# A change to a kernel

A Trainium2 kernel in raw Bass. Each change is traced through the code before it is run; then its result is given, and at the end why.

## The inputs

From the reference program:

~~~python
kernel_name = 'mk_flamingo_gated_d2_seqx_r2_f53e9f'
~~~

The reference program's inputs, by name, type and shape:

~~~text
x: float32 [8, 512, 512]
ctx_1024: float32 [8, 120, 512]
mask_BxS2_ik0: int32 [8, 120]
g_xattn: float32 [2]
g_ffn: float32 [2]
L0_xattn_W_q: float32 [512, 512]
L0_xattn_W_k: float32 [512, 512]
L0_xattn_W_v: float32 [512, 512]
L0_xattn_W_o: float32 [512, 512]
L0_ffn_Wc: float32 [512, 32, 4]
L0_ffn_bc: float32 [32, 4]
L0_ffn_W1: float32 [32, 4, 512, 32]
L0_ffn_b1: float32 [32, 4, 32]
L0_ffn_W2: float32 [32, 4, 512, 32]
L0_ffn_b2: float32 [32, 4, 512]
L1_xattn_Wq: float32 [512, 512]
L1_xattn_bq: float32 [512]
L1_xattn_Wk: float32 [512, 512]
L1_xattn_bk: float32 [512]
L1_xattn_Wv: float32 [512, 512]
L1_xattn_bv: float32 [512]
L1_xattn_Wo: float32 [512, 512]
L1_xattn_bo: float32 [512]
L1_ffn_W_r: float32 [512, 512]
L1_ffn_W_k: float32 [512, 512]
L1_ffn_W_v: float32 [512, 512]
L1_ffn_mu_r: float32 [512]
L1_ffn_mu_k: float32 [512]
~~~

## The kernel

This version passes the check below. Parts that the changes do not touch are left out, as marked.

~~~python
from collections import namedtuple
from contextlib import ExitStack
import concourse.bass as bass
import numpy as np
from concourse import mybir
ALU = mybir.AluOpType
ACT = mybir.ActivationFunctionType
AX = mybir.AxisListType
F32 = mybir.dt.float32
F32R = mybir.dt.float32r
I32 = mybir.dt.int32
P = 128
B, T, D = 8, 512, 512
S2 = 120
H, DK = 16, 32
C = D // P
NT = T // P
HJ = P // DK
ES, EF, G = 128, 32, 32
NG = B * T // G
GB = T // G
GT = P // G
NTILE = B * NT
EJ = P // EF
EK = ES // EJ
# ... lines 26 to 64 left out
Front = namedtuple("Front", "cleared front_written written groups_read spare_banks banks")
# ... lines 66 to 76 left out
    def over(self, name, shape, other, dt=F32):
# ... lines 78 to 110 left out
def keys_and_values(nc, sb, sem, bank, ctx_t, weights, biases, mask, mask_t, x, kh_d, kl_d, v_d, norms_d, following):
    N = B * S2
    HALF = N // 2
    NB, NK, NV, NX = 4, 3, 4, 2
# ... lines 115 to 148 left out
    KEPT, MEANS, FILLS, RENEW = {7: (0, 1), 8: (2, 3)}, {9: (0, 1), 11: (2, 3)}, {12: 0, 13: 1, 14: 2, 15: 3}, 23
# ... lines 150 to 284 left out
    def vector(dve):
# ... lines 286 to 326 left out
        for n, (lay, kind, u) in enumerate(units):
# ... lines 328 to 333 left out
            src = own_bank(n)
            following.begin_dve(dve, 2 * n)
            if kind == "k":
# ... lines 337 to 339 left out
                if lay:
                    dve.scalar_tensor_tensor(out=kl[:, k, :], in0=src[:, 0:HALF], scalar=bk[:, u // 2:u // 2 + 1],
                                             in1=f(kh[:, k, :]), op0=ALU.add, op1=ALU.subtract).then_inc(k_lo, 1)
                else:
                    dve.tensor_tensor(kl[:, k, :], src[:, 0:HALF], f(kh[:, k, :]), ALU.subtract).then_inc(k_lo, 1)
# ... lines 345 to 355 left out
            if n in MEANS:
# ... lines 357 to 359 left out
                of = slice(MEANS[n][0], MEANS[n][-1] + 1)
                steps.link(dve.tensor_tensor(mean[:, of], mean[:, of],
# ... lines 362 to 383 left out
    def tensor(pe):
# ... lines 385 to 387 left out
        for n, (lay, kind, u) in enumerate(units):
# ... lines 389 to 391 left out
            if n >= NB:
                was, of, k = units[n - NB]
                pe.wait_ge(v_done if of == "v" else k_lo, 8 * was + k + 1)
# ... lines 395 to 424 left out
class Tiles:
    def __init__(self, nc, before, rooms):
        self.nc, self.rooms, self.places = nc, rooms, {}
        self.before = {name: at for place in before for name, at in place.at.items()}
# ... lines 429 to 431 left out
    def __call__(self, name, shape, dt=F32):
        for of, (skip, size), names in self.rooms:
            if name in names.split():
                if (of, skip) not in self.places:
                    start = self.before[of] + skip
                    self.places[of, skip] = Place(self.nc, start, start + size)
                return self.places[of, skip](name, shape, dt)
    def over(self, name, shape, other, dt=F32):
        return self.nc.alloc_sbuf_tensor_at(name, shape, dt, offset=self.at[other])
class Uses:
    def __init__(self, before, turn, last, after=(), first=None):
        self.before, self.turn, self.last, self.after = before, turn, last, after
        self.first = turn if first is None else first
    def n(self, i, kind, k):
        known = i is None or isinstance(i, int)
# ... lines 447 to 457 left out
def attention(nc, lay, io, early, late, sem, eight, after, front=None, turned_place=None):
    route, merge = lay == 0, lay == 1
    if route:
        S = Uses(["score"], ["score"] * 3 + ["bc"] + ["max"] * C + ["score"], ["score"] * 3 + ["bc"])
# ... lines 462 to 467 left out
        S = Uses(["score"], ["score"] * 3 + ["ln1", "bc"] + ["max"] * C + ["score"],
                 ["score"] * 3 + ["bc"])
# ... lines 470 to 480 left out
    shapes = dict(
# ... lines 482 to 489 left out
        wcl=([P, C, ES], F32R), bcol=([P, 1], F32), tie=([P, G], F32), lg=([P, T], F32), gmax=([P, GB], F32),
        perm=([P, T], F32), chosen=([P, NT, ES], F32), bq=([P, C], F32), bo=([P, D], F32), b2h=([ES, D], F32R), b2s=([ES, D], F32),
        b2l=([ES, D], F32R), rp=([ES, NT, GT, D], F32), permb=([ES, T], F32R), sums=([S2, H, DK], F32),
# ... lines 493 to 503 left out
    else:
        allot(early, "wqh wql xth xtl rp xn permb b2h b2l bo x qh ql pvs woh wol pr ath atl kbd kl mpick vals pick bc b2s mx "
# ... lines 506 to 518 left out
        raw_c = early.over(n_("raw_c"), [P, C, ES], n_("wcl"))
        sums = pick
    else:
        bq, bo, b2h, b2l, b2s, rp, permb, sums = (tile[n] for n in "bq bo b2h b2l b2s rp permb sums".split())
        b2 = early.over(n_("b2"), [ES, D], n_("b2l"))
    blank = xr[:, 0, :] if route else late.over(n_("blank"), [P, C * P], n_("bc"))[:, :]
    picks = blank[:, 0:C * S2].rearrange("p (c s) -> p c s", c=C)
    xn_0 = None if route else late.over(n_("xn_0"), [P, NT, D], n_("ql"))
    names = ("s0", "s1", "s2", "s3", "v", "w", "t", "m")
    bank = dict(zip(names, eight))
    full, free = {k: sem(n_("full_" + k)) for k in names}, {k: sem(n_("free_" + k)) for k in names}
    x_in, x_st = sem(n_("x_in")), sem(n_("x_st"))
    k_in, kbd_in, v_in = sem(n_("k_in")), sem(n_("kbd_in")), sem(n_("v_in"))
    w_in = [sem(n_(f"w_in{i}")) for i in range(3)]
    c_in = sem(n_("c_in"))
    w_hi, w_lo = [sem(n_(f"w_hi{i}")) for i in range(2)], [sem(n_(f"w_lo{i}")) for i in range(2)]
    const = sem(n_("const"))
    e_hi, e_lo, gated = sem(n_("e_hi")), sem(n_("e_lo")), sem(n_("gated"))
    ve_done, rstd_done = sem(n_("ve_done")), sem(n_("rstd_done"))
    xt_hi, q_hi, a_hi, a_lo = (sem(n_(s)) for s in ("xt_hi", "q_hi", "a_hi", "a_lo"))
    dchain, fchain = sem(n_("dchain")), sem(n_("fchain"))
    normed, step = sem(n_("normed")), sem(n_("step"))
    if route:
        xr_in, xn_st, perm_st, chosen_st = (sem(n_(s)) for s in ("xr_in", "xn_st", "perm_st", "chosen_st"))
        centred, scaled, xt_lo = sem(n_("centred")), sem(n_("scaled")), sem(n_("xt_lo"))
        permed, yt_hi = sem(n_("permed")), sem(n_("yt_hi"))
        x_first = [sem(n_(f"x_first{j}")) for j in range(XS - 1)]
        nve_done, nrstd_done, norm_st, nchain = (sem(n_(s)) for s in ("nve_done", "nrstd_done", "norm_st", "nchain"))
    else:
        bo_in = sem(n_("bo_in"))
        bo_gated, bo_added, sums_done = sem(n_("bo_gated")), sem(n_("bo_added")), sem(n_("sums_done"))
        rp_in, permb_in = [sem(n_(f"rp_in{t}")) for t in range(NT)], sem(n_("permb_in"))
        b2_in, rp_biased = sem(n_("b2_in")), sem(n_("rp_biased"))
    last_turn = lambda i: isinstance(i, int) and i == B - 1
    first_turn = lambda i: isinstance(i, int) and i == 0
    next_to_last = lambda i: isinstance(i, int) and i == B - 2
    prior = lambda i: None if first_turn(i) else i - 1
    ahead_by = lambda i, n: not isinstance(i, int) or i < B - n
    def turns(eng, turn, last=1, begin=2 if route else 1):
        for i in range(begin):
            turn(i)
        with eng.Fori(begin, B - last) as i:
            turn(i)
        for i in range(B - last, B):
            turn(i)
    quarter = lambda a, q: a[:, :, q * TQ:(q + 1) * TQ]
    rows = lambda w: w.rearrange("(c p) n -> p c n", p=P)
    tokens = lambda a: a.rearrange("(t p) d -> p t d", p=P)
    def load_x(sp, j, sem_=x_in):
        sp.dma_start(xs[:, place_of(j)], tokens(io["x"][j])).then_inc(sem_, 16)
    def load_turned(sp, j):
        sp.dma_start(xr[:, :, :], rows(io["x_t"][j])).then_inc(xr_in, 16)
        sp.dma_start(mr[:, :], io["norms"][j].rearrange("p a t -> (p a t)").partition_broadcast(P)).then_inc(xr_in, 16)
    def load_keys(sp, j):
        cols = bass.ds(j * S2, S2)
        src = io["kh"].rearrange("(c j p) s -> j p c s", p=DK, j=HJ)
        for a in range(HJ):
            sp.dma_start(f(kbd[a * DK:(a + 1) * DK, :, a * S2:(a + 1) * S2]), src[a][:, :, cols])\
              .then_inc(kbd_in, 16)
        sp.dma_start(f(kl[:, :, :]), rows(io["kl"])[:, :, cols]).then_inc(k_in, 16)
# ... lines 579 to 587 stand in the diff
        sp.dma_start(raw_q[:, :, :], rows(io["wq"])).then_inc(w_in[0], 16)
    def load_output_weight(sp):
        sp.dma_start(raw_o[:, :, :], rows(io["wo"])).then_inc(w_in[1], 16)
    def load_gates(sp):
        sp.dma_start(gate[:, 0:1], io["gate"].partition_broadcast(P)).then_inc(c_in, 16)
        sp.dma_start(gate[:, 1:2], io["gate_before"].partition_broadcast(P)).then_inc(c_in, 16)
    def load_weights(sp):
        load_query_weight(sp)
        sp.dma_start(raw_c[:, :, :], rows(io["wc"])).then_inc(w_in[2], 16)
        load_gates(sp)
        sp.dma_start(bcol[:, :], io["bc"].rearrange("(p a) -> p a", a=1)).then_inc(c_in, 16)
        sp.dma_start(tie[:, :], io["tie"].partition_broadcast(P)).then_inc(c_in, 16)
    def load_first(sp):
        sp.wait_ge(const, 3)
        load_turned(sp, 0)
    def load_first_keys(sp):
        load_keys(sp, 0)
        load_v(sp, 0)
    def load_second(sp):
        sp.wait_ge(xt_lo, C)
        load_turned(sp, 1)
        load_x(sp, 3, x_first[3])
    def spread_rows(pool, steps, q):
        rows_of = blank.rearrange("p (g j i) -> p g j i", g=C, j=HJ)
        for d in range(2):
            steps.link(pool.affine_select(out=rows_of, in_=rows_of, compare_op=ALU.not_equal, fill=1.0,
                                          base=-DK * q - d, pattern=[[-2 * HJ, C], [-2, HJ], [0, DK]],
                                          channel_multiplier=1))
    def row_of_head(pool, steps):
        steps.link(pool.memset(pick[:, :, :], 0.0))
        for d in range(2):
            steps.link(pool.affine_select(out=pick[:, :, :], in_=pick[:, :, :], compare_op=ALU.not_equal, fill=1.0,
                                          base=-d, pattern=[[-2, H], [1, DK]], channel_multiplier=0))
        pool.drain().then_inc(const, 1)
    def constants(pool, n):
        steps = Steps(pool, fchain, CONST_STEPS[n][0] if n in CONST_STEPS else 0)
        if n == 0:
            steps.link(pool.memset(ident[:, :], 0.0))
            steps.link(pool.affine_select(out=ident[:, :], in_=ident[:, :], compare_op=ALU.not_equal, fill=1.0,
                                          base=0, pattern=[[-1, P]], channel_multiplier=1))
            steps.link(pool.memset(mhalf[:, :], -0.5))
            steps.link(pool.memset(mx[:, :, :, :], 0.0))
            pool.drain().then_inc(const, 1)
            steps.link(pool.memset(f(kbd[:, :, :]), 0.0))
            pool.drain().then_inc(const, 1)
            if route:
                steps.link(pool.memset(blank, 0.0))
        if n in (2, 5):
            for q in range(0, 2) if n == 2 else range(2, 4):
                spread_rows(pool, steps, q)
        if n == 8:
            steps.link(pool.tensor_copy(bc[:, :, :], blank.rearrange("p (g n) -> p g n", g=C)))
            steps.link(pool.memset(picks, 0.0))
            for j in range(HJ):
                steps.link(pool.affine_select(out=picks, in_=picks, compare_op=ALU.not_equal, fill=1.0,
                                              base=-DK * j, pattern=[[-1, C], [0, S2]], channel_multiplier=1))
            steps.link(pool.tensor_copy(mpick[:, :, :], picks))
            pool.drain().then_inc(const, 1)
        if n == 11:
            row_of_head(pool, steps)
        assert steps.n == (CONST_STEPS[n][1] - (merge and n == 0) if n in CONST_STEPS else 0)
    def spread_tables(pool):
# ... lines 650 to 660 left out
        front.groups_read(pool, 3)
# ... lines 662 to 669 left out
            act.activation(wch[:, :, :], raw_c[:, :, :], ACT.Copy).then_inc(e_hi, 1)
    def query_weights_low(dve):
        low_parts(dve, 0)
        dve.wait_ge(e_hi, 1)
        dve.tensor_tensor(wcl[:, :, :], raw_c[:, :, :], f(wch[:, :, :]), ALU.subtract).then_inc(e_lo, 1)
    def output_weights_high(act):
        act.wait_ge(w_in[1], 16)
        for c in range(C):
            act.activation(woh[:, c], raw_o[:, c], ACT.Copy).then_inc(w_hi[1], 1)
    def low_parts(eng, i):
        hi, lo, raw = ((wqh, wql, raw_q), (woh, wol, raw_o))[i]
        for c in range(C):
            eng.wait_ge(w_hi[i], c + 1)
            eng.tensor_tensor(lo[:, c], raw[:, c], f(hi[:, c]), ALU.subtract).then_inc(w_lo[i], 1)
    def first_norm(pool, j, cs):
        by_token = mr[:, :].rearrange("q (p a t) -> q a t p", a=2, t=NT)
        mean, rstd_ = by_token[:, 0], by_token[:, 1]
        of = lambda c: xr[:, c].rearrange("q (t p) -> q t p", p=P)
        for c in cs:
            pool.wait_ge(xr_in, 32 * (j + 1))
            pool.tensor_tensor(of(c), of(c), mean, ALU.subtract).then_inc(centred, 1)
        for c in cs:
            pool.wait_ge(centred, C * j + c + 1)
            pool.tensor_tensor(of(c), of(c), rstd_, ALU.mult).then_inc(scaled, 1)
    def first_norm_high(act, j, cs=range(C)):
        for c in cs:
            act.wait_ge(scaled, C * j + c + 1)
            act.activation(xth[:, c], xr[:, c], ACT.Copy).then_inc(xt_hi, 1)
    def first_norm_low(dve, j, cs=range(C)):
        for c in cs:
            dve.wait_ge(xt_hi, C * j + c + 1)
            dve.tensor_tensor(xtl[:, c], xr[:, c], f(xth[:, c]), ALU.subtract).then_inc(xt_lo, 1)
    def max_bank(i, r, t):
        if i is None:
            k, uses = MT[t % 2]
            return k, uses.n(None, "max", 2 * r + t // 2)
        return f"s{t}", S.n(i, "max", r)
    def turned(i, c):
        if i is not None:
            return f"s{c}", S.n(i, "ln1", 0)
        return FOUR[c][0], FOUR[c][1].n(None, "ln1", 0)
    def load_behind(sp, u):
        if u is None:
            sp.wait_ge(front.cleared, 1)
            load_x(sp, 0)
        if u == 5:
            load_perm(sp, 0)
            sp.dma_start(b2[:, :], io["b2"]).then_inc(w_in[2], 16)
            load_gates(sp)
            sp.dma_start(bq[:, :], io["bq"]).then_inc(c_in, 16)
        if u == FRONT_U:
            front.front_written(sp)
            for t in range(NT):
                load_experts(sp, 0, t)
            load_query_weight(sp)
        if u == FRONT_U + 2:
            sp.wait_ge(const, 2)
            load_keys(sp, 0)
            sp.dma_start(bo[:, :], io["bo"].partition_broadcast(P)).then_inc(bo_in, 16)
        if u == EK - 1:
            for k, uses in TW:
                sp.wait_ge(full[k], uses.n(None, "merge", 1) + 1)
            load_perm(sp, 1)
            for t in range(NT):
                load_experts(sp, 1, t)
        if u == 24:
            load_x(sp, 1)
        if u == 28:
            load_v(sp, 0)
    FRONT_U = EK // 4 + 1
    def sync(sp):
        if route:
            for j in range(3):
                load_x(sp, j, x_first[j])
        else:
            for q in range(4):
                front.written(sp, q)
            load_output_weight(sp)
            front.groups_read(sp, 3)
            sp.dma_start(b2s[:, :], io["b2"]).then_inc(b2_in, 16)
        def store_normed(i):
            sp.dma_start(io["xn_out"][:, :, bass.ds((i - 1) * NT, NT), :].rearrange("c p t d -> p c t d"),
                         xn[:, :, :, :]).then_inc(xn_st, 16)
        def store_perm(i):
            sp.wait_ge(permed, i)
            sp.dma_start(io["perm"][:, bass.ds((i - 1) * T, T)], perm[:, :]).then_inc(perm_st, 16)
        def store_chosen(i):
            sp.wait_ge(free["t"], TB.n(i, "chosen", 0) + 1)
            sp.dma_start(io["chosen"][:, bass.ds((i - 1) * NT, NT)], chosen[:, :, :]).then_inc(chosen_st, 16)
        def turn(i):
            last, tail = last_turn(i), route and not first_turn(i)
            ahead = not last and not (isinstance(i, int) and i == B - 2)
            if route and last:
                for k, uses in WV:
                    sp.wait_ge(full[k], uses.n(B - 2, "q", 1) + 1)
                sp.wait_ge(xn_st, 16 * (B - 2))
                sp.wait_ge(chosen_st, 16 * (B - 2))
                sp.wait_ge(x_st, 16 * (B - 3))
                after[0].load_ahead(sp, 0)
            if merge and next_to_last(i):
                sp.wait_ge(full["t"], TB.n(i, "merge", 0) + 1)
                after[0].load_x(sp, 0)
            if merge and last:
                for k, uses in WV:
                    sp.wait_ge(full[k], uses.n(B - 2, "q", 1) + 1)
                sp.wait_ge(x_st, 16 * (B - 2))
                after[0].load_constants(sp)
                after[0].load_weight(sp, 0)
                sp.wait_ge(full["v"], V.n(i, "pv", 3) + 1)
                after[0].load_weight(sp, 1)
                after[0].load_x(sp, 1)
                sp.wait_ge(full["s3"], S.n(i, "bc", 0) + 1)
                after[0].load_weight(sp, 2)
            if tail:
                sp.wait_ge(normed, NT * i)
                store_normed(i)
            if route and ahead:
                sp.wait_ge(xt_lo, C * (i + 2))
                if tail:
                    sp.sem_inc(step, 1)
                    sp.wait_ge(norm_st, 16 * i)
                    sp.sem_inc(step, 1)
                load_turned(sp, i + 2)
            if merge and ahead:
                for k, uses in TW:
                    sp.wait_ge(full[k], uses.n(i, "merge", 1) + 1)
# ... lines 796 to 845 left out
    def gpsimd(pool):
# ... lines 847 to 858 left out
        def add_experts_bias(j, ts):
            if isinstance(j, int) and j == 2 and 0 in ts:
                pool.wait_ge(b2_in, 16)
            for t in ts:
                pool.wait_ge(rp_in[t], 16 * GT * (j + 1))
                for a in range(GT):
                    pool.tensor_tensor(rp[:, t, a], rp[:, t, a], b2s[:, :], ALU.add).then_inc(rp_biased, 1)
# ... lines 866 to 869 left out
        if merge:
            power(0)
            front.groups_read(pool, 2)
# ... lines 873 to 915 left out
    def scalar(act, step_of=None):
        def turned_high(i, cs):
            for c in cs:
                k, use = turned(i, c)
# ... lines 920 to 935 left out
        def choices_out(i):
            at_once = isinstance(i, int) and i >= B - 1
            act.wait_ge(full["t"], TB.n(i, "chosen", 0) + 1)
            if not at_once and not (isinstance(i, int) and i == 1):
# ... lines 940 to 959 left out
        def turn(i):
# ... lines 961 to 1001 left out
            if merge and first_turn(i):
                for of in (2, 3):
                    front.written(act, of)
# ... lines 1005 to 1026 left out
        def behind(act, p):
            if p == 20:
                act.wait_ge(front.cleared, 1)
# ... lines 1030 to 1055 left out
    def vector(dve, step_of=None):
# ... lines 1057 to 1060 left out
        def variance(steps, count, ins):
# ... lines 1062 to 1066 left out
            if not (isinstance(count, int) and count == 0):
# ... lines 1068 to 1091 left out
        def apply(x, count, to=xn):
            if route and not (isinstance(count, int) and count == 0):
                dve.wait_ge(xn_st, 16 * count)
            dve.wait_ge(rstd_done, count + 1)
            for t in range(NT):
                if route:
                    out, of = to[:, :, t, :], x[:, t, :].rearrange("p (c d) -> p c d", c=C)
                else:
                    out, of = to[:, t, :], x[:, t, :]
                dve.tensor_scalar(out, of, mv[:, t, 0:1], rstd[:, t:t + 1],
# ... lines 1102 to 1112 left out
        def turned_low(i, j, cs):
            for c in cs:
                k, _ = turned(i, c)
# ... lines 1116 to 1123 left out
        def queries(j, ms):
            for m in ms:
                k = WV[m % 2][0]
                dve.wait_ge(q_hi, C * j + m + 1)
                src, dst = bank[k][:, :], ql[:, m]
                if merge:
                    ins = dve.scalar_tensor_tensor(out=dst, in0=src, scalar=bq[:, m:m + 1], in1=f(qh[:, m]),
                                                   op0=ALU.add, op1=ALU.subtract)
                else:
                    ins = dve.tensor_tensor(dst, src, f(qh[:, m]), ALU.subtract)
# ... lines 1134 to 1155 left out
        def behind(dve, p):
            if p == 20:
                dve.wait_ge(front.cleared, 1)
# ... lines 1159 to 1180 left out
            if p == 2 * EK - 1:
# ... lines 1182 to 1186 left out
        def choose(steps, i):
            dve.wait_ge(full["t"], TB.n(i, "logits", 0) + 1)
            grouped = lambda a: a.rearrange("p (n t) -> p n t", t=G)
            dve.scalar_tensor_tensor(out=grouped(lg[:, :]), in0=grouped(bank["t"][:, :]),
                                     scalar=bcol[:, 0:1],
                                     in1=tie[:, :].unsqueeze(1).broadcast_to([P, GB, G]),
# ... lines 1193 to 1195 left out
            if not (isinstance(i, int) and i == 1):
                dve.wait_ge(perm_st, 16 * (i - 1))
            dve.tensor_tensor(grouped(perm[:, :]), grouped(lg[:, :]),
                              gmax[:, :].unsqueeze(2).broadcast_to([P, GB, G]), ALU.is_equal)\
# ... lines 1200 to 1202 left out
        def turn(i):
# ... lines 1204 to 1217 left out
            elif not last:
# ... lines 1219 to 1221 left out
                if first_turn(i):
                    for q in (2, 3):
                        front.written(dve, q)
# ... lines 1225 to 1295 left out
    def tensor(pe, banks_read=None, step_of=None):
        def first_norm(i, cs):
            pe.wait_ge(normed, NT * (1 if i is None else i + 2))
            for c in cs:
                k, use = turned(i, c)
                pe.wait_ge(free[k], use)
                src = xn_0 if i is None else xn
                for t in range(NT):
                    last = pe.transpose(bank[k][:, t * P:(t + 1) * P], src[:, t, c * P:(c + 1) * P],
# ... lines 1305 to 1314 left out
        def first_ready(i):
            def ready(c):
                if route:
                    pe.wait_ge(xt_lo, C * (0 if i is None else i + 1) + c + 1)
                else:
                    k, use = turned(i, c)
# ... lines 1321 to 1364 left out
        def merge_tile(i, j, t):
# ... lines 1366 to 1371 left out
            if biased:
                pe.wait_ge(rp_biased, GT * (NT * (i - 1) + t + 1))
            else:
                pe.matmul(out[:, :], permb[:, cols], b2h[:, :], start=True, stop=False, skip_group_check=True)
                pe.matmul(out[:, :], permb[:, cols], b2l[:, :], start=False, stop=False, skip_group_check=True)
                pe.wait_ge(rp_in[t], 16 * GT * (j + 1))
            for a in range(GT):
                col = t * P + a * G
                last = pe.matmul(out[a * G:(a + 1) * G, :], f(permb[:, col:col + G]), rp[:, t, a, :],
                                 start=biased, stop=True, skip_group_check=True)
            last.then_inc(full[k], 1)
        def behind(pe, p):
            if p == 20:
                pe.wait_ge(front.cleared, 1)
            if p == MERGE_AT:
                pe.wait_ge(e_lo, 1)
                front.spare_banks(pe)
# ... lines 1389 to 1405 left out
            if p == 2 * EK - 1:
                pe.wait_ge(const, 4)
                front.banks(pe)
# ... lines 1409 to 1589 left out
def experts(nc, sb, sem, eight, io, behind):
    XQ = NTILE // 4
    WG, WE = EK // 4, 4 * EJ
    SETS, TS = NTILE // 4, 4
    RB, RO, KS, RW = 6, 4, 8, 4
    NQ = NG // 4
    EARLY = 2
    EW, GS = ES // WG, NG // SETS
# ... lines 1598 to 1602 left out
    gt = sb["late"]("e_gt", [P, WG, WG, EW, GS])
    w2_rest = sb["late"]("e_w2", [P, 4 * KS * D + 8])
    xc = [sb["late"]("e_xc0", [P, NTILE, P]), sb["tables"]("e_xc1", [P, NTILE, P])]
    w1, b1 = sb["late"]("e_w1", [P, RW, WE, EF]), sb["late"]("e_b1", [P, EK])
    inner = sb["tables"]("e_inner", [P, EK, NG])
    chosen = sb["weights"]("e_chosen", [P, NTILE, ES])
    ring = [x[:, :, :].rearrange("p n d -> p (n d)").rearrange("p (q e d) -> p q e d", e=EJ, d=D) for x in (chosen, xc[1])]
    by_step = lambda a: a.rearrange("p (k d) -> p k d", d=D)
    turned = lambda c: c % 2 == 1
    w2 = [by_step(xc[0][:, :, :].rearrange("p n d -> p (n d)"))] + \
        [by_step(w2_rest[:, g * KS * D:(g + 1) * KS * D]) for g in range(3)]
    gbank, hbank = [eight[i] for i in (0, 1, 2, 3, 4, 7)], [eight[i] for i in (5, 6)]
# ... lines 1615 to 1629 left out
    def slot(u):
        return ring[u % RO // 2][:, u % 2]
    def round_of(u):
        if u < EK // 4:
            return 0, u
        return 1 + (u - EK // 4) % 3, (u - EK // 4) // 3
    def result_on_act(p, q):
        return q == 0 or (p >= MERGE_AT and (p % 2 == 1 or MERGE_AT < p <= NORM_AT))
    def result_bank(p, q):
        b = 2 * (p % 2) + q
        return b, uses(b, SETS * C) + p // 2
    def load_tokens(sp, c, q):
        tiles = slice(q * XQ, (q + 1) * XQ)
        sp.dma_start(xc[c % 2][:, tiles], io["xn"][c, :, tiles]).then_inc(x_in[c % 2][q], 16)
    def load_choices(sp, q):
        tiles = slice(q * XQ, (q + 1) * XQ)
        sp.dma_start(chosen[:, tiles], io["chosen"][:, tiles]).then_inc(chosen_in[q], 16)
    def load_w1(sp, r):
        c, w = r // WG, r % WG
        sp.dma_start(w1[:, r % RW], io["w1"][c * P:(c + 1) * P, w * WE * EF:(w + 1) * WE * EF].rearrange(
            "p (e f) -> p e f", f=EF)).then_inc(w1_in[r % RW], 16)
    def load_w2(sp, g, q):
        sp.dma_start(w2[g][:, q:q + 1], io["w2"].rearrange("(g k p) d -> g p k d", p=P, k=KS)[g][:, q:q + 1])\
          .then_inc(w2_in[g], 16)
    def load_ahead(sp, part):
        if part == 0:
            for q in range(3):
                load_tokens(sp, 0, q)
                load_choices(sp, q)
            sp.dma_start(b1[:, :], io["b1"]).then_inc(b1_in, 16)
            for r in range(RW):
                load_w1(sp, r)
        elif part == 1:
            tiles = slice(NTILE - 2 * NT, NTILE - NT)
            sp.dma_start(xc[0][:, tiles], io["xn"][0, :, tiles]).then_inc(x_in[0][3], 16)
        else:
            for q in range(4):
                load_tokens(sp, 1, q)
    def sync(sp):
        for c in range(C):
            for s in range(SETS):
                for a in range(4):
                    b, n = use(SETS * c + s, a)
                    sp.wait_ge(g_full[b], n + 1)
                if c:
                    sp.wait_ge(h_full[s % 2], (SETS * (c - 1) + s) // 2 + 1)
                    load_w1(sp, WG * (c - 1) + s + RW)
                if c == 1 and s < 4:
                    load_tokens(sp, 2, s)
                if c == 1 and s % 2:
                    load_tokens(sp, 3, s // 2)
                for n in W2_AT.get((c, s), ()):
                    load_w2(sp, *divmod(n, KS))
                if c == C - 1 and s == 4:
                    behind[0].load(sp, None)
        for s in range(WG - RW):
            sp.wait_ge(h_full[s % 2], (SETS * (C - 1) + s) // 2 + 1)
            load_w1(sp, WG * (C - 1) + s + RW)
        for u in range(EK):
            for p in (2 * u, 2 * u + 1):
                for q in range(2):
# ... lines 1691 to 1697 stand in the diff
        for q in range(RO):
            sp.wait_ge(out_st[q], 16 * (EK // 4 // RO))
    def written(eng, q):
        eng.wait_ge(out_st[q], 16 * (EK // RO))
    def gathered(c, s, a):
        b, _ = use(SETS * c + s, a)
        ts = slice(TS * a, TS * (a + 1))
        dst = gt[:, :, s, :, ts] if turned(c) else gt[:, s, :, :, ts]
        return dst, gbank[b][:, :].rearrange("p (t w e) -> p w e t", t=TS, w=WG)
    def block_read(eng, c, s):
        if c:
            eng.wait_ge(h_full[s % 2], (WG * (c - 1) + s) // 2 + 1)
    def evict_act(act, c, s, banks):
        block_read(act, c, s)
        for a in banks:
            b, n = use(SETS * c + s, a)
            act.wait_ge(g_full[b], n + 1)
            dst, src = gathered(c, s, a)
            act.activation(dst, src, ACT.Copy).then_inc(g_free[b], 1)
    def evict_dve(dve, c, s, banks):
        block_read(dve, c, s)
        for a in banks:
            b, n = use(SETS * c + s, a)
            dve.wait_ge(g_full[b], n + 1)
            dst, src = gathered(c, s, a)
            dve.tensor_copy(dst, src).then_inc(g_free[b], 1)
    def scalar(act):
        def results(p):
            u = p // 2
            if p % 2 == 0 and u >= RO:
                act.wait_ge(out_st[u % RO], 16 * (u // RO))
            for q in range(2):
                if result_on_act(p, q):
                    b, n = result_bank(p, q)
                    act.wait_ge(g_full[b], n + 1)
                    act.activation(slot(u)[:, 2 * (p % 2) + q], gbank[b][:, :], ACT.Copy).then_inc(g_free[b], 1)
            behind[0].act(act, p)
        for c in range(1, C):
            for s in range(SETS):
                evict_act(act, c, s, [a for a in range(4) if on_act(s, a)])
        for w in range(WG):
            part = inner[:, 4 * w:4 * w + 4, :]
            act.wait_ge(h_free[w % 2], (WG * (C - 1) + w) // 2 + 1)
            act.activation(part, part, ACT.Relu).then_inc(relued, 1)
            if w >= EARLY:
                results(2 * (w - EARLY))
                results(2 * (w - EARLY) + 1)
        for p in range(2 * (WG - EARLY), 2 * EK):
            results(p)
    def vector(dve):
        def results(p):
            u = p // 2
            if p % 2 == 0 and u >= RO:
                dve.wait_ge(out_st[u % RO], 16 * (u // RO))
            for q in range(2):
                if not result_on_act(p, q):
                    b, n = result_bank(p, q)
                    dve.wait_ge(g_full[b], n + 1)
                    dve.tensor_copy(slot(u)[:, 2 * (p % 2) + q], gbank[b][:, :]).then_inc(g_free[b], 1)
            behind[0].dve(dve, p)
        def add(c, w):
            part = inner[:, 4 * w:4 * w + 4, :]
            dve.wait_ge(h_full[w % 2], (WG * c + w) // 2 + 1)
            src = hbank[w % 2][:, :].rearrange("p (k n) -> p k n", n=NG)
            if c == 0:
                before = b1[:, 4 * w:4 * w + 4].unsqueeze(2).broadcast_to([P, 4, NG])
                if w == 0:
                    dve.wait_ge(b1_in, 16)
            else:
                before = part
            dve.tensor_tensor(part, src, before, ALU.add).then_inc(h_free[w % 2], 1)
        for c in range(1, C + 1):
            for s in range(SETS):
                add(c - 1, s)
                if c < C:
                    evict_dve(dve, c, s, [a for a in range(4) if not on_act(s, a)])
                if c == C and s >= EARLY:
                    results(2 * (s - EARLY))
                    results(2 * (s - EARLY) + 1)
        for p in range(2 * (WG - EARLY), 2 * EK):
            results(p)
    def emptied(pe, c, s):
        for a in range(4):
            b, n = use(SETS * c + s, a)
            pe.wait_ge(g_free[b], n + 1)
    def gather(pe, c, s, tokens=None):
        if c == 0 and s % 2 == 0 and s < SETS - 2:
            pe.wait_ge(chosen_in[s // 2], 16)
        if s % 2 == 0:
            pe.wait_ge(x_in[c % 2][s // 2], 16 * (c // 2 + 1))
        for a in range(4):
            b, n = use(SETS * c + s, a)
            pe.wait_ge(g_free[b], n)
        for t in range(TS):
            for a in range(4):
                rows = slice(a * G, (a + 1) * G)
                b, _ = use(SETS * c + s, a)
                lhs = xc[c % 2][rows, TS * s + t, :] if tokens is None else tokens[rows, 0, t, :]
                ins = pe.matmul(gbank[b][:, t * ES:(t + 1) * ES], lhs,
                                chosen[rows, TS * s + t, :], start=True, stop=True)
                if t == TS - 1:
                    ins.then_inc(g_full[b], 1)
    def tensor(pe):
        def hidden(c, w):
            if w == 0:
                for b in range(RB):
                    pe.wait_ge(g_free[b], uses(b, SETS * (c + 1)))
            r = WG * c + w
            pe.wait_ge(w1_in[r % RW], 16 * (r // RW + 1))
            pe.wait_ge(h_free[w % 2], (WG * c + w) // 2)
# ... lines 1808 to 1815 stand in the diff
        def results(p):
            h, n = round_of(p // 2)
            if h == 0 and p % 2 == 0:
                pe.wait_ge(relued, n + 1)
                if n % 2 == 0:
                    pe.wait_ge(w2_in[n // 2], 16 * KS)
            for q in range(2):
                b, use_of = result_bank(p, q)
                pe.wait_ge(g_free[b], use_of)
            for c in range(4):
                for q in range(2):
                    a, k = 2 * (p % 2) + q, 4 * n + c
                    rows, (b, _) = slice(a * EF, (a + 1) * EF), result_bank(p, q)
                    ins = pe.matmul(gbank[b][c * NQ:(c + 1) * NQ, :], inner[rows, k, h * NQ:(h + 1) * NQ],
                                    w2[k // KS][rows, k % KS, :], start=True, stop=True, skip_group_check=True)
                    if c == 3:
                        ins.then_inc(g_full[b], 1)
            behind[0].pe(pe, p)
        for c in range(1, C + 1):
            if c < C:
                gather(pe, c, 0)
            for s in range(SETS):
                hidden(c - 1, s)
                if c < C and s:
                    gather(pe, c, s)
                if c == C and s >= EARLY:
                    results(2 * (s - EARLY))
                    results(2 * (s - EARLY) + 1)
        for p in range(2 * (WG - EARLY), 2 * EK):
            results(p)
    def clear(pool, numbers):
        b, n = use(2 * SETS, 0)
        pool.wait_ge(g_full[b], n + 1)
        pool.sem_clear(numbers)
        pool.drain().then_inc(cleared, 1)
        pool.wait_ge(relued, WG)
    def groups_read(pool, number):
        last = max(u for u in range(EK) if round_of(u)[1] < 2 * number)
        b, n = result_bank(2 * last + 1, 1)
        pool.wait_ge(g_full[b], n + 1)
    def spare_banks(pe):
        for b in (4, 5):
            pe.wait_ge(g_free[b], uses(b, SETS * C))
        for w in range(2):
            pe.wait_ge(h_free[w], WG * C // 2)
    def banks(pe):
        for q in range(2):
            for p in (2 * EK - 2, 2 * EK - 1):
                b, n = result_bank(p, q)
                pe.wait_ge(g_free[b], n + 1)
    return Engines(sync, gpsimd=clear, scalar=scalar, vector=vector, tensor=tensor), \
        Begun(load_ahead, gather, emptied, evict_act, evict_dve, on_act, chosen), \
        Front(cleared, front_written, written, groups_read, spare_banks, banks)
def feed_forward(nc, tile, sem, eight, ident, mhalf, io):
    BANK = dict(f_k0=0, f_k1=1, f_v0=2, f_v1=3, f_t0=6, f_t1=5, f_r0=7, f_r1=4)
    TURN_BANK = ("f_t0", "f_t1", "f_v0", "f_v1")
    def turned(i, c):
        if i is None:
            return TURN_BANK[c % 2], c // 2
        return TURN_BANK[c], i + 2 if c < 2 else 3 * i + 1
    def out_use(i, t):
        return 3 * i + 1 + t // 2 + (0 if last_turn(i) else 1)
    last_turn = lambda i: isinstance(i, int) and i == B - 1
# ... lines 1879 to 1937 left out
    def transposed(act, i, chunks=range(C)):
        for c in chunks:
            k, use = turned(i, c)
# ... lines 1941 to 1962 left out
    def mixes(dve, steps, i, j, a, chunks=range(C)):
        for c in chunks:
            if a == 0:
                k, use = turned(i, c)
# ... lines 1967 to 1984 left out
    def transposes(pe, i, chunks=range(C)):
        pe.wait_ge(xn_done, NT * (1 if i is None else i + 2))
        for c in chunks:
            k, use = turned(i, c)
# ... lines 1989 to 1995 left out
    def sync(sp):
        def turn(i):
            if not isinstance(i, int):
# ... lines 1999 to 2032 left out
    def scalar(act):
        def turn(i):
# ... lines 2035 to 2046 left out
            if not last_turn(i):
                transposed(act, i)
                if isinstance(i, int) and i == 0:
# ... lines 2050 to 2065 left out
    def vector(dve):
# ... lines 2067 to 2070 left out
        def turn(i):
# ... lines 2072 to 2081 left out
            if not last_turn(i):
                mixes(dve, steps, i, i + 1, 0)
                if isinstance(i, int) and i == 0:
# ... lines 2085 to 2102 left out
                dve.scalar_tensor_tensor(out=tmp[:, t % 2], in0=th[:, t], scalar=1.0, in1=bank[f"f_v{t % 2}"][:, :],
                                         op0=ALU.add, op1=ALU.mult).then_inc(free[f"f_v{t % 2}"], 1)
                dve.wait_ge(free[f"f_v{t % 2}"], out_use(i, t) + 1)
                xt_ = x4[:, i % 4, t]
                dve.scalar_tensor_tensor(out=xt_, in0=tmp[:, t % 2], scalar=gate[:, 0:1], in1=xt_,
                                         op0=ALU.mult, op1=ALU.add).then_inc(out_done, 1)
                if t == 0 and not last_turn(i):
                    mixes(dve, steps, i, i + 1, 1, (2, 3))
        TURN = LN_STEPS + C
        turn(0)
        with dve.Fori(1, B - 1) as i:
            turn(i)
        turn(B - 1)
    def tensor(pe, banks_read):
        pe.wait_ge(w_lo[0], C)
        def turn(i):
            pe.wait_ge(mix_lo[0], C * (i + 1))
            for m in range(C):
                cols = slice(m * P, (m + 1) * P)
                pe.wait_ge(free[f"f_k{m % 2}"], 2 * i + m // 2)
                three_passes(pe, bank[f"f_k{m % 2}"][:, :], lambda c: (wh[0][:, c, cols], wl[0][:, c, cols]),
                             lambda c: (xm[0][0][:, c], xm[0][1][:, c])).then_inc(full[f"f_k{m % 2}"], 1)
            banks_read(pe)
            if not last_turn(i):
                transposes(pe, i)
            pe.wait_ge(w_lo[1], C)
            pe.wait_ge(mix_lo[1], C * (i + 1))
            for t in range(NT):
                cols = slice(t * P, (t + 1) * P)
                pe.wait_ge(free[f"f_r{t % 2}"], 2 * i + t // 2)
                three_passes(pe, bank[f"f_r{t % 2}"][:, :], lambda c: (xm[1][0][:, c, cols], xm[1][1][:, c, cols]),
                             lambda c: (wh[1][:, c], wl[1][:, c])).then_inc(full[f"f_r{t % 2}"], 1)
            pe.wait_ge(w_lo[2], C)
            pe.wait_ge(k_lo, C * (i + 1))
            for t in range(NT):
                cols = slice(t * P, (t + 1) * P)
                if last_turn(i) and t == NT - 1:
                    for h, of in enumerate(HALVES):
                        k, use = half_bank(h)
                        pe.wait_ge(free[k], use)
                        three_passes(pe, bank[k][:, 0:D // 2], lambda c: (kh[:, c, cols], kl[:, c, cols]),
                                     lambda c: (wh[2][:, c, of], wl[2][:, c, of])).then_inc(full[k], 1)
                    break
                pe.wait_ge(free[f"f_v{t % 2}"], out_use(i, t))
                three_passes(pe, bank[f"f_v{t % 2}"][:, :], lambda c: (kh[:, c, cols], kl[:, c, cols]),
                             lambda c: (wh[2][:, c], wl[2][:, c])).then_inc(full[f"f_v{t % 2}"], 1)
        with pe.Fori(0, B - 1) as i:
            turn(i)
        turn(B - 1)
    return Engines(sync, gpsimd, scalar, vector, tensor), \
        Prepared(load_x, load_weight, load_constants, high_parts, low_parts, tanh_gate, power, first_token, mixes_low,
                 transposed, mixes_high, stats_first, variance_first, norm_first, mixes_first, transposes, banks_back)
def build(nc, a, out):
    def dram(name, shape, dt=F32):
        return nc.dram_tensor(name, shape, dt).ap()
    N = B * S2
    kh_d = [dram(f"s_kh{i}", (D, N)) for i in range(2)]
    kl_d = [dram(f"s_kl{i}", (D, N)) for i in range(2)]
    v_d = [dram(f"s_v{i}", (N, D + 1)) for i in range(2)]
    x1_d, x3_d, xn_d = dram("s_x1", (B, T, D)), dram("s_x3", (B, T, D)), dram("s_xn", (C, P, NTILE, P))
# ... lines 2163 to 2169 stand in the diff
    second = dict(x=x1_d, wq=a["q1"], wo=a["o1"], gate=a["g_xattn"][1:2], gate_before=a["g_ffn"][0:1],
                  bq=a["bq"], bo=a["bo"], kh=kh_d[1], kl=kl_d[1], v=v_d[1], x_out=x3_d, perm=perm_d, rp=rp_d,
                  b2=a["b2"])
    third = dict(w=[a["wk"], a["wr"], a["wv"]], mu=[a["mu_k"], a["mu_r"]], gate=a["g_ffn"][1:2], x=x3_d, out=out)
    with ExitStack() as ctx:
        eight = [ctx.enter_context(nc.psum_tensor(f"b{i}", [P, 512], F32)) for i in range(8)]
        sem = Semaphores(nc)
        base, split, top = nc.sbuf_base, nc.sbuf_base + EARLY_BYTES, nc.sbuf_top
        WQ = 4 * 2 * C * D
        spaces = dict(late=Place(nc, split, top), weights=Place(nc, base, split), tables=Place(nc, base + 32 + WQ, split))
        behind, later = [], []
        ex, begun, front = experts(nc, spaces, sem, eight, dict(
            chosen=chosen_d, xn=xn_d, w1=a["w1"], b1=a["b1"], w2=a["w2"],
            rp=rp_d), behind)
        mine = len(sem.held)
        l0, ahead = attention(nc, 0, first, Place(nc, base, split), Place(nc, split, top), sem, eight, [begun],
                              turned_place=Place(nc, top - 4 * KB - 32, top))
        kv, banks_read = keys_and_values(nc, Place(nc, split, top), sem, eight, a["ctx_t"],
                                         [a["k0"], a["v0"], a["k1"], a["v1"]], [a["bk"], a["bv"]], a["mask"],
                                         a["mask_t"], a["x"], kh_d, kl_d, v_d, norms_d, ahead)
        numbers = sem.passed(mine, len(sem.held))
        tiles = Tiles(nc, spaces.values(), SECOND_ROOMS)
        l1, banks_free, ident, mhalf, prologue = attention(nc, 1, second, tiles, tiles, sem, eight, later, front)
        behind.append(prologue)
        last_tiles = Tiles(nc, [*spaces.values(), *tiles.places.values()], FFN_ROOMS)
        ffn, prepared = feed_forward(nc, last_tiles, sem, eight, ident, mhalf, third)
        later.append(prepared)
        with nc.Block() as block:
            @block.sync
            def _(sp):
                kv.sync(sp)
                l0.sync(sp)
                ex.sync(sp)
                l1.sync(sp)
                ffn.sync(sp)
            @block.gpsimd
            def _(pool):
                kv.gpsimd(pool)
                l0.gpsimd(pool)
                ex.gpsimd(pool, numbers)
                l1.gpsimd(pool)
                ffn.gpsimd(pool)
            @block.scalar
            def _(act):
                kv.scalar(act)
                l0.scalar(act)
                ex.scalar(act)
                l1.scalar(act)
                ffn.scalar(act)
            @block.vector
            def _(dve):
                kv.vector(dve)
                l0.vector(dve)
                ex.vector(dve)
                l1.vector(dve)
                ffn.vector(dve)
            @block.tensor
            def _(pe):
                kv.tensor(pe)
# ... lines 2229 to 2234 left out
def kernel(**inputs):
# ... lines 2236 to 2240 left out
    arrays = dict(
# ... lines 2242 to 2245 left out
        w1=by_use(g["L0_ffn_W1"]).transpose(1, 0, 2).reshape(D, ES * EF),
        b1=by_use(g["L0_ffn_b1"]).reshape(EK, P).T,
        w2=by_use(g["L0_ffn_W2"]).transpose(0, 2, 1).reshape(ES * EF, D),
# ... lines 2249 to 2263 left out
~~~

## The check

Each version is built for the chip and then run in the instruction-level simulator with its race detector on. The run must end, and the outputs must be finite and agree with the reference within bounds. A version can fail by a data race, a semaphore race, a deadlock, NaN or inf, wrong values, a read of memory that it has not written, or a refusal by the build. The simulator fills memory that was never written with NaN and refuses most reads of bytes that still belong to an earlier tile.

## Change 1, to the kernel above

~~~diff
--- before.py
+++ after.py
@@ -579,9 +579,10 @@
     def load_v(sp, j):
         sp.dma_start(v[:, :], io["v"][bass.ds(j * S2, S2), :]).then_inc(v_in, 16)
     def load_experts(sp, j, t):
-        src = io["rp"].rearrange("u c j (a t) s d -> (u c) s j t a d", a=GT)
+        of = 0 if isinstance(j, int) and j < B // 2 else 1
+        src = io["rp"][:, :, 0:4 * EJ * D].rearrange("u (c j a t) (h s d) -> (u c) s h j t a d", c=4, a=GT, t=NT, s=EJ, d=D)
         for a in range(GT):
-            sp.dma_start(rp[:, t, a:a + 1], src[:, :, bass.ds(j, 1), t, a]).then_inc(rp_in[t], 16)
+            sp.dma_start(rp[:, t, a:a + 1], src[:, :, bass.ds(j - B // 2 * of, 1), of, t, a]).then_inc(rp_in[t], 16)
     def load_perm(sp, j):
         sp.dma_start(f(permb[:, :]), io["perm"][:, bass.ds(j * T, T)]).then_inc(permb_in, 16)
     def load_query_weight(sp):
@@ -1691,7 +1692,7 @@
                     b, n = result_bank(p, q)
                     sp.wait_ge(g_free[b], n + 1)
             h, n = round_of(u)
-            sp.dma_start(io["rp"][n, :, 2 * h:2 * h + 2].rearrange("c j g e d -> c (j g) e d"), slot(u))\
+            sp.dma_start(io["rp"][n, :, h * EJ * D:(h + 1) * EJ * D], slot(u).rearrange("p e d -> p (e d)"))\
               .then_inc(out_st[u % RO], 16)
             behind[0].load(sp, u)
     def front_written(sp):
@@ -1808,8 +1809,9 @@
             for b in range(4):
                 for a in range(EJ):
                     e = EJ * b + a
-                    rhs = gt[:, w, :, e, :] if turned(c) else gt[:, :, w, e, :]
-                    out = hbank[w % 2][a * EF:(a + 1) * EF, b * NG:(b + 1) * NG].rearrange("p (s g) -> p s g", g=GS)
+                    rhs = (gt[:, w, :, e, :] if turned(c) else gt[:, :, w, e, :]).rearrange("p (j h) g -> p j h g", j=2)
+                    out = hbank[w % 2][a * EF:(a + 1) * EF, b * NG:(b + 1) * NG]\
+                        .rearrange("p (h j g) -> p j h g", j=2, g=GS)
                     ins = pe.matmul(out, w1[:, r % RW, b * EJ + a, :], rhs, start=True, stop=True,
                                     skip_group_check=True)
             ins.then_inc(h_full[w % 2], 1)
@@ -2163,7 +2165,7 @@
     norms_d = dram("s_norms", (B, P, 2, NT))
     perm_d = dram("s_perm", (ES, B * T))
     chosen_d = dram("s_chosen", (P, NTILE, ES))
-    rp_d = dram("s_rp", (EK // 4, 4, B, GB, EJ, D))
+    rp_d = dram("s_rp", (EK // 4, P, 4 * EJ * D + 2 * D))
     first = dict(x=a["x"], x_t=a["x_t"], norms=norms_d, wq=a["q0"], wo=a["o0"], gate=a["g_xattn"][0:1],
                  gate_before=a["g_ffn"][0:1], wc=a["wc"], bc=a["bc"], tie=a["tie"], kh=kh_d[0], kl=kl_d[0],
                  v=v_d[0], x_out=x1_d, xn_out=xn_d, perm=perm_d, chosen=chosen_d)
~~~

### Trace

1. Hunks in diff order.
- `load_experts`: the source view of `rp`, a new `of`, and the index `bass.ds(j - B // 2 * of, 1), of`; it fills the `rp` tile and increments `rp_in[t]`.
- `ex.sync`: the store of `slot(u)` into `rp` DRAM; it increments `out_st[u % RO]`.
- `hidden`: the matmul's `rhs` and `out` patterns over `gt` and `hbank`; it increments `h_full`.
- `rp_d`: new shape (EK//4, P, 4*EJ*D + 2*D).

2. Constants: B=8, EK=32, WG=8, SETS=8, NG=128, NQ=32, GS=16, GB=16, EJ=4, RO=4, D=512. So `rp_d` is now (8, 128, 9216), where columns 8192..9215 are padding. The old shape was (8, 4, 8, 16, 4, 512).

3. `hidden`: `gt[...]` gives [P, 8, 16] over sets s. The split "(j h)" with j=2 makes s = 4j + h. The output columns "(h j g)" place set s at 32h + 16j + g. For s=0 that is column 0; for s=1 (h=1, j=0) column 32; for s=4 (h=0, j=1) column 16; for s=7 column 112. Both patterns are [p, 2, 4, 16], 128 elements, inside one bank and one row strip. The columns of b stay at b*128, so the written area and the `h_full`/`h_free` counts do not move. Three free dims fit the 4-D tensor layout that the Trainium skill's SBUF page describes. `add` puts `hbank` into `inner` column by column with a bias broadcast over n, so the permutation carries through. This closes.

4. `results` reads `inner[rows, k, h * NQ:(h + 1) * NQ]`. Round h used to hold sets 2h and 2h+1; it now holds sets h and h+4. With set s equal to batch s (4 tiles of 128 tokens), batch 0 is in h=0, batch 1 in h=1, batch 2 in h=2, batch 3 in h=3, batch 4 in h=0.

5. Store: row p of `slot(u)` is c*32 + 16j + g, columns e*512 + d. The destination `io["rp"][n, :, h*2048:(h+1)*2048]` is [128, 2048], the same shape. The load's "(c j a t)" with c=4, a=4, t=4 leaves j=2, and "(h s d)" needs 8192 = 4*4*512. The axes become (u c), s, h, j, t, a, d, and the index supplies h, then j. For j=0: of=0, h=0, j=0. For j=1: of=0, h=1. For j=5: of=1, h=1. The mapping is right where `of` is right.

6. Question: is each batch in DRAM before its load? `round_of(u)`: u=0..7 gives h=0; after that h = 1 + (u-8)%3 and n = (u-8)//3. Round h=1 is therefore u = 8, 11, 14, 17, 20, 23, 26, 29, with n=7 at u=29.
- Batch 0 is loaded at u == FRONT_U = 9, after `front.front_written(sp)`. The printed wait `out_st[q], 16 * (EK // 4 // RO)` is 32 on each of four semaphores, covering u=0..7, which is all of h=0. This closes.
- Batch 1 is loaded at `if u == EK - 1`, u=31. Under the old layout batches 0 and 1 both lay in h=0, already covered. Now batch 1 lies in h=1, whose last stores are u=26 and u=29.

7. Which waits precede the load at u=31? The lines are `for k, uses in TW: sp.wait_ge(full[k], uses.n(None, "merge", 1) + 1)`, `load_perm(sp, 1)`, then `load_experts(sp, 1, t)`. Those are PE merge counts. The printed merge code waits on `rp_in` for batch 0, not on `out_st`.
Indirect order: before its store at u, `ex.sync` waits on `g_free` from the evictions of u, and those evictions wait `out_st[u % RO], 16 * (u // RO)`. At u=31 that is `out_st[3]` >= 112, which covers u=27 and earlier on that slot. At u=30 it is `out_st[2]` >= 112, covering u=26. At u=29 it is `out_st[1]` >= 112, covering u=25. The eighth increment of 16 on `out_st[1]`, from u=29, would be awaited only by an eviction at u=33, which does not exist.

8. Could a later wait stand before the load? `written(eng, q)` waits for 16*8 = 128, but `l1.sync` calls it for q in range(4) after `ex.sync` has ended, while `load_behind` runs inside `ex.sync` through `behind[0].load(sp, u)`. It protects batch 2 onward, not batch 1.

9. Does being on one queue order them? Both are SP DMAs: the store of u=29 writes `rp[7, :, 2048:4096]`, and the load of batch 1 reads rows c*32 + 0..15 of those columns, for the partitions of unit n=7 (112..127). The Trainium skill's DMA page states that two DMAs through one queue are not ordered when one reads what the other wrote; only the completion semaphore orders them. Nothing waits on u=29's. The two accesses overlap in DRAM with no order, on every schedule.

10. Further: `of` is 1 for any `j` that is not a Python int. `turns` has `begin=2 if route else 1`, so for merge the default loop starts at a register i=1. The printed waits, and `j == 2` as an int in `add_experts_bias`, suggest j = i + 2, so batch 3 would be addressed with h = -1 and row group 1. Unless the builder checks index ranges, that would read columns from 7168 of the row above, padding included. The call to `turns` in `sync` and the load's line in `turn` are among the lines left out, so this stays a possibility. In time it would come after the u=31 load, unless the builder checks index ranges.

11. The padding columns are read by no correctly indexed load. SBUF use is unchanged, and DRAM grows by 8*128*1024*4 bytes, 4 MiB. `groups_read` counts n over every h, so `w2` reuse is unaffected.

12. Weighing: the unordered store of u=29 against the load of batch 1 at u=31 is certain from printed lines and comes early. The negative index for batch 3 rests on unseen lines. The forecast is a data race on DRAM `s_rp`.

Verdict before the run: it fails with a data race (chance of passing: 5 in 100).

### Result

The version failed with a data race.

~~~text
RaceCondition: Single-core race (core 0)
READ(s_rp) without proper synchronization with prior op WRITE(s_rp) that updates e_out_st1 to 128, but this READ only waited on e_out_st1 >= 112. Both are SDMA packets (numbered per (queue, engine) ring, over the whole run, in the order their producers registered them): prior is packets on HWDGE queue of SP (qSPDynamicHW) engines 0,1,2,3,4,5,6,7,8,9,10,11,12,13,14,15 (#331 on engine 0); current is packets on HWDGE queue of SP (qSPDynamicHW) engines 0,1,2,3,4,5,6,7,8,9,10,11,12,13,14,15 (#335 on engine 0): the two DMAs spray these bytes over their engines differently (or the simulator does not  [cut]
Prior Instruction I-1109 :  SP DMACopy wait:S[e_g_free3]>=51 out=[dt.float32@s_rp_set+8259584:[[9216, 128], [1, 2048]]] in=[dt.float32@e_chosen_56_set+2048:[[4096, 128], [1, 2048]]] queue=qSPDynamicHW mode=Copy oob_is_err=True cce_op=AluOpType.bypass single_packet=False ant_dge_precooked=True  update:S[e_out_st1]+=16
Current Instruction I-1123 :  SP DMACopy out=[dt.float32@a1_rp_149_set:[[8192, 128], [1, 1], [1, 512]]] in=[dt.float32@s_rp_set+2048:[[294912, 32], [512, 4], [1, 512]]] queue=qSPDynamicHW mode=Copy oob_is_err=True cce_op=AluOpType.bypass single_packet=False ant_dge_precooked=False  update:S[a1_rp_in0]+=16
~~~

## Trying a fix

Steps 6, 7 and 9 found it: I-1109 is the store of u=29, raising `e_out_st1` to 128; I-1123, batch 1's load, follows only 112. The message is cut after its queue remark. The load needs `out_st[1]` at 128, which `front.written(sp, 1)` supplies.

~~~diff
--- before.py
+++ after.py
@@ -731,4 +731,5 @@
             for k, uses in TW:
                 sp.wait_ge(full[k], uses.n(None, "merge", 1) + 1)
+            front.written(sp, 1)
             load_perm(sp, 1)
             for t in range(NT):
~~~

The wait for 128 covers u=29; evictions already cover u=26 and the earlier units of h=1. All eight stores on `out_st[1]` are issued before it, so it cannot deadlock, and no count changes. The remaining risk is step 10: a register `j` of 3 would get `of` = 1. The call to `turns` is left out, so a pass is only somewhat more likely than not. Chance of passing: 60 in 100.

The patched version passed the check.

The run confirms that waiting for `out_st[1]` at 128 closes the race, and that the kept indexing gives right values in the simulator; the patched version was not run on a chip. The patch cures the fault and keeps the whole change. It also holds back a line that does not need the wait: `load_perm(sp, 1)`, which does not read `rp`, now waits for u=29 too. The wait could stand just after that line. The forecast's `j` of 3 was a guess at left-out lines.

## Why change 1 failed

The rule comes from the DMA page of the Trainium skill: a DMA that reads what an earlier DMA wrote needs the earlier one's full completion count, and sharing a queue does not order them. Before the change, batches 0 and 1 shared h=0, stored by u=7 and covered by `front.front_written(sp)` at 32. By the same page a chip could read stale rows (not run).

The trace in hindsight. The forecast was right, by the right cause: step 7 found that u=29's completion is not awaited before the load, and step 9 supplied the rule. Two phrases overreach. Step 7, "would be awaited only by an eviction at u=33", and step 9, "Nothing waits on u=29's", are false as worded: `written` waits 16 · (32 // 4) = 128 on `out_st[1]` in `l1.sync`, as step 8 says, but after the load. Step 10 guessed j = i + 2 from printed hints and a loop start at 1 from the printed default of `turns`; the lines that decide both are left out. The patched version keeps that indexing and passed, so the simulator met no fault there. The permutation checked in steps 3 to 5 is likewise the one that passed.

To carry over. When a change alters which stores in DRAM a load reads, find every such store and check that its full completion count is awaited, directly or through another engine's wait, before that load is issued, even when both DMAs go out from the same engine.
